# A change to a kernel

A Trainium2 kernel in raw Bass. Each change is traced through the code before it is run; then its result is given, and at the end why.

## The inputs

From the reference program:

~~~python
kernel_name = 'mk_conv_seq_d2_conv_nchw384_r4_236d52'
~~~

The reference program's inputs, by name, type and shape:

~~~text
x: float32 [32, 96, 16, 16]
L0_conv_qkv_w: float32 [96, 288]
L0_conv_qkv_b: float32 [288]
L0_conv_proj_w: float32 [96, 96]
L0_conv_proj_b: float32 [96]
L0_conv_rel_bias: float32 [225, 12]
L0_conv_norm1_g: float32 [96]
L0_conv_norm1_b: float32 [96]
L0_conv_norm2_g: float32 [96]
L0_conv_norm2_b: float32 [96]
L0_conv_fc1_w: float32 [96, 384]
L0_conv_fc1_b: float32 [384]
L0_conv_fc2_w: float32 [384, 96]
L0_conv_fc2_b: float32 [96]
L1_conv_ln_g: float32 [96, 16, 16]
L1_conv_ln_b: float32 [96, 16, 16]
L1_conv_wq_p: float32 [8, 12, 12]
L1_conv_bq_p: float32 [8, 12]
L1_conv_wq_d: float32 [96, 1, 3, 3]
L1_conv_bq_d: float32 [96]
L1_conv_wk_p: float32 [8, 12, 12]
L1_conv_bk_p: float32 [8, 12]
L1_conv_wk_d: float32 [96, 1, 3, 3]
L1_conv_bk_d: float32 [96]
L1_conv_wv_p: float32 [8, 12, 12]
L1_conv_bv_p: float32 [8, 12]
L1_conv_wv_d: float32 [96, 1, 3, 3]
L1_conv_bv_d: float32 [96]
L1_conv_alpha: float32 [8]
L1_conv_w_f: float32 [96, 96]
L1_conv_b_f: float32 [96]
~~~

## The kernel

This version passes the check below. Parts that the changes do not touch are left out, as marked.

~~~python
from contextlib import ExitStack
import numpy as np
import concourse.bass as bass
from concourse import mybir
ALU = mybir.AluOpType
ACT = mybir.ActivationFunctionType
AX_X = mybir.AxisListType.X
F32 = mybir.dt.float32
B, C, H, W = 32, 96, 16, 16
N = H * W
HEADS, HD = 12, 8
WS, SS = 8, 4
WN = WS * WS
GROUP = 4
NG = HEADS // GROUP
PAIRS = 2
HP = HEADS // 2
SC = HEADS * WN
VC = HD + 1
HID = 4 * C
HT = HID // 128
REL = 2 * WS - 1
NH2, HC = 8, 12
SET_HEADS = 3
SET = SET_HEADS * HC
SETS = -(-NH2 // SET_HEADS)
EPS = 1e-5
SCALE = HD ** -0.5
PADW = W + 2
SIDE = 3
TAPS = SIDE * SIDE
STACK = SIDE * SET + SIDE + 1
ROWS = H * PADW
CHUNK = 2 * N
BLOCKED = -1e30
def need(engine, semaphore, count):
    if isinstance(count, int) and count <= 0:
        return
    engine.wait_ge(semaphore, count)
def led_image_loop(engine, step, tail=1, between=None):
    step(-2, -1, 0)
    if between:
        between()
    step(-1, -1, 1)
    image_loop(engine, step, tail)
def image_loop(engine, step, tail=1, lead=1, between=None, start=0):
    for half in range(lead):
        for par in range(2):
            if half * 2 + par >= start:
                step(half * 2 + par, half, par)
        if between:
            between(half)
    with engine.Fori(lead, B // 2 - tail) as i:
        step(i * 2, i, 0)
        step(i * 2 + 1, i, 1)
    for half in range(B // 2 - tail, B // 2):
        step(half * 2, half, 0)
        step(half * 2 + 1, half, 1)
def real(t):
    return not isinstance(t, int) or 0 <= t < B
def past(t):
    return isinstance(t, int) and t >= B
def is_image(t, other):
    return isinstance(t, int) and t == other
def build(nc, a, debug=None):
    ctx = ExitStack()
    with ctx:
        def sb(name, shape, dt=F32):
            return ctx.enter_context(nc.sbuf_tensor(name, shape, dt))
        def sem(name):
            return ctx.enter_context(nc.semaphore(name))
# ... lines 72 to 87 left out
        if debug == 1:
            dump(nc, sem, stream, a["out"])
            return
        mixed = sb("mixed", [C, B * N])
        stats = sb("stats", [C, B, 6])
        with ExitStack() as p2:
            mlp(nc, p2, sem, stream, mixed, stats, center, average, w)
        if debug == 2:
            dump(nc, sem, mixed, a["out"])
            return
        with ExitStack() as p3:
            channel_attention(nc, p3, sem, mixed, stats, ident, average, w, a["c_stack_ones"], a["out"])
def dump(nc, sem, stream, out):
    done = sem("dumped")
    with nc.Block() as block:
        @block.sync
        def _(sp):
            for t in range(B):
                sp.dma_start(out[t].rearrange("c h w -> c (h w)"), stream[:, t * N:(t + 1) * N]).then_inc(done, 16)
            sp.wait_ge(done, 16 * B)
def grid(ap, width=W):
    return ap.rearrange("p (r c) -> p r c", c=width)
def windows(ap):
    return ap.rearrange("p (a w r c) -> p a w r c", a=2, w=2, r=WS)
def weight_loads(a, w):
    def column(name, k=0, n=C):
        return a[name][k * n:(k + 1) * n].rearrange("(c a) -> c a", a=1)
# ... lines 115 to 127 left out
    for k, n in enumerate("qkv"):
# ... lines 129 to 133 left out
        for name, flat in (("point_b", a[f"L1_conv_b{n}_p"].rearrange("h (c a) -> (h c) a", a=1)),
                           ("taps", a[f"L1_conv_w{n}_d"].rearrange("c a i j -> c (a i j)")),
                           ("taps_b", a[f"L1_conv_b{n}_d"].rearrange("(c a) -> c a", a=1))):
            for g in range(SETS):
                count = min(SET, C - g * SET)
                loads.append((w[name][k * SET:k * SET + count, g] if name == "taps" else
                              w[name][k * SET:k * SET + count, g:g + 1], flat[g * SET:g * SET + count]))
    loads += [(w["alpha"][h * HC:(h + 1) * HC, :],
               a["L1_conv_alpha"][h:h + 1].rearrange("(b a) -> b a", a=1).to_broadcast((HC, 1))) for h in range(NH2)]
    return loads
def window_attention(nc, ctx, a, sem, stream, ident, center, average, w_late, weights_in, zeroed_points):
    def sb(name, shape, dt=F32):
        return ctx.enter_context(nc.sbuf_tensor(name, shape, dt))
    def bank(name, count=1):
        return ctx.enter_context(nc.psum_tensor(name, [128, count, 512], F32))
# ... lines 149 to 163 left out
    eps = sb("eps", [C, 1])
    rstd = sb("rstd", [C, N])
    normed = sb("normed", [C, 2 * PAIRS, 2, WN])
    q_sb = sb("q_sb", [C, N])
# ... lines 168 to 195 left out
    s = {n: sem(n) for n in (
        "rolled", "centred_ready", "squares_ready", "var_ready", "log_ready", "rstd_ready", "normed_ready",
        "q_ready", "k_ready", "q_copied", "k_copied", "v_ready", "v_copied",
        "scores_ready", "biased", "peak_ready", "shifted", "probs_ready", "turned", "turned_copied",
        "pv_ready", "recip_ready", "heads_ready", "ot_ready", "ot_copied", "proj_ready", "residual_done")}
    FIRST, SECOND = 9, 4
    LEAD = 3
# ... lines 203 to 205 left out
    def _(sp):
        def column(name):
            return a[name].rearrange("(c a) -> c a", a=1)
        first = ((center[:, :], a["c_center"]), (average[:, :], a["c_average"]), (w_in[:, :], a["L0_conv_qkv_w"]),
                 (cols[:, 0:1], column("L0_conv_norm1_g")), (cols[:, 1:2], column("L0_conv_norm1_b")),
                 *((cols[:, 2 + k:3 + k], a["L0_conv_qkv_b"][k * C:(k + 1) * C].rearrange("(c a) -> c a", a=1))
                   for k in range(3)),
                 (head_mask[:, :], a["c_head_mask"]))
        second = ((shift_mask[:, :, :], a["c_shift_mask"]), (ident[:, :], a["c_ident"]),
                  (w_proj[:, :], a["L0_conv_proj_w"]), (cols[:, 5:6], column("L0_conv_proj_b")))
        assert (len(first), len(second)) == (FIRST, SECOND)
        late = weight_loads(a, w_late)
        def step(t, half, par):
            need(sp, s["rolled"], (t - 1) * 3)
            xt = x[bass.ds(t, 1)] if not isinstance(t, int) else x[t:t + 1]
            xt = xt.rearrange("a c h w -> c (a h w)")
            sp.dma_start(x_in[:, par, 0:N - SS * W], xt[:, SS * W:N]).then_inc(x_landed[par], 16)
            sp.dma_start(x_in[:, par, N - SS * W:N], xt[:, 0:SS * W]).then_inc(x_landed[par], 16)
        def after_pair(half):
            if half == 0:
                sp.wait_ge(zeroed_points, 4)
            for dst, src in late[half::LEAD]:
                sp.dma_start(dst, src).then_inc(weights_in, 16)
        for dst, src in first:
            sp.dma_start(dst, src).then_inc(consts_in, 16)
        step(0, 0, 0)
        step(1, 0, 1)
        for dst, src in second:
            sp.dma_start(dst, src).then_inc(second_in, 16)
        table = a["L0_conv_rel_bias"]
        for upper in range(2):
            for y in range(WS):
                runs = bass.AP(table.tensor, y * REL * HEADS, [[HEADS, WS], [REL * HEADS, WS], [1, WS * HEADS]])
                at = upper * WN + y * WS
                sp.dma_start(rel_rows[at:at + WS, :, :].rearrange("p (r c) h -> p r (c h)", r=WS),
                             runs).then_inc(rel_in, 16)
        image_loop(sp, step, lead=LEAD, between=after_pair, start=2)
        sp.wait_ge(weights_in, 16 * len(late))
    @block.gpsimd
    def _(pool):
        nc.gpsimd.memset(w_late["point"][:, :, :], 0.0).then_inc(zeroed_points, 1)
        nc.gpsimd.memset(w_late["taps"][:, :, :], 0.0).then_inc(zeroed_points, 1)
        nc.gpsimd.memset(w_late["point_b"][:, :], 0.0).then_inc(zeroed_points, 1)
        nc.gpsimd.memset(w_late["taps_b"][:, :], 0.0).then_inc(zeroed_points, 1)
        nc.gpsimd.memset(v_blocks[:, :, :, :, :, :, :], 0.0).then_inc(zeroed, 1)
        nc.gpsimd.memset(eps[:, :], EPS).then_inc(zeroed, 1)
        pool.wait_ge(zeroed, 2)
        for e in range(2):
            for par in range(2):
                nc.gpsimd.memset(v_blocks[64 * e:64 * e + 64, par, :, :, :, e, HD:VC], 1.0).then_inc(zeroed, 1)
        def subtract_peak(t, p):
            u = t * 2 + p
            pool.wait_ge(s["peak_ready"], u + 1)
            sc = scores[:, p, :].rearrange("p (h m) -> p h m", m=WN)
            nc.gpsimd.tensor_tensor(sc, sc, peak[:, p, :].unsqueeze(2).to_broadcast((128, HEADS, WN)),
                                    ALU.subtract).then_inc(s["shifted"], 1)
        def step(t, half, par):
            subtract_peak(t, 0)
            subtract_peak(t, 1)
        image_loop(pool, step)
    @block.scalar
    def _(act):
        def square(t):
            act.wait_ge(s["centred_ready"], t + 1)
            need(act, s["var_ready"], t)
            nc.scalar.activation(squares[:, :], centred, ACT.Square).then_inc(s["squares_ready"], 1)
        def inverse_deviation(t):
            act.wait_ge(s["var_ready"], t + 1)
            need(act, s["rstd_ready"], t)
            nc.scalar.activation(log_var[:, :], ps_var, ACT.Ln, bias=eps[:, 0:1]).then_inc(s["log_ready"], 1)
            act.wait_ge(s["log_ready"], t + 1)
            need(act, s["normed_ready"], t)
            nc.scalar.activation(rstd[:, :], log_var[:, :], ACT.Exp, scale=-0.5).then_inc(s["rstd_ready"], 1)
        def copy_q(t):
            act.wait_ge(s["q_ready"], t + 1)
            need(act, s["scores_ready"], t * 2)
            nc.scalar.activation(q_sb[:, :], ps_q, ACT.Identity, bias=b_q[:, 0:1], scale=SCALE).then_inc(s["q_copied"], 1)
        def copy_v(t, par):
            act.wait_ge(s["v_ready"], t + 1)
            need(act, s["pv_ready"], (t - 1) * 2)
            for e in range(2):
                src = ps_v[64 * e:64 * e + 64].rearrange("p w (q e d) -> p w q e d", q=HP, e=2)
                for p in range(PAIRS):
                    nc.scalar.copy(v_blocks[64 * e:64 * e + 64, par, p, 0:HP, :, e, 0:HD],
                                   src[:, 2 * p:2 * p + 2, :, e, :].rearrange("p w q d -> p q w d")).then_inc(s["v_copied"], 1)
        def exponent(t, p):
            act.wait_ge(s["shifted"], t * 2 + p + 1)
            nc.scalar.activation(scores[:, p, :], scores[:, p, :], ACT.Exp).then_inc(s["probs_ready"], 1)
        def copy_turned(t, p):
            u = t * 2 + p
            act.wait_ge(s["turned"], u + 1)
            need(act, s["pv_ready"], u)
            nc.scalar.copy(probs_t[:, :], ps_probs[:, :, :].rearrange("p k c -> p (k c)")[:, 0:SC]).then_inc(s["turned_copied"], 1)
        def copy_ot(t, p, par):
            act.wait_ge(s["ot_ready"], t * 2 + p + 1)
            need(act, s["proj_ready"], t - 1)
            nc.scalar.copy(out_t[:, par, p * 2 * WN:(p + 1) * 2 * WN], ps_ot).then_inc(s["ot_copied"], 1)
# ... lines 303 to 305 left out
        def step(t, half, par):
            if real(t):
                copy_ot(t, 0, par)
            if real(t + 2):
                square(t + 2)
            if real(t):
                copy_turned(t, 1)
            if real(t + 2):
                inverse_deviation(t + 2)
            if real(t + 1):
                exponent(t + 1, 0)
            if real(t):
                copy_ot(t, 1, par)
            if real(t + 2):
                copy_q(t + 2)
            if real(t + 1):
                copy_turned(t + 1, 0)
            if real(t + 2):
                copy_v(t + 2, par)
            if real(t + 1):
                exponent(t + 1, 1)
        led_image_loop(act, step)
    @block.vector
    def _(dve):
        dve.wait_ge(consts_in, 16 * FIRST)
        nc.vector.tensor_scalar(w_qkv[:, :], w_in[:, :], cols[:, 0:1], None, ALU.mult).then_inc(set_up, 1)
        dve.wait_ge(pe_set, 3)
        nc.vector.tensor_tensor(b_q[:, :], ps_a[0:C, 0, 0:1], cols[:, 2:3], ALU.add).then_inc(set_up, 1)
        nc.vector.tensor_tensor(b_k[:, :], ps_a[0:C, 0, 1:2], cols[:, 3:4], ALU.add).then_inc(set_up, 1)
        nc.vector.tensor_tensor(b_v[:, :], ps_a[0:C, 0, 2:3], cols[:, 4:5], ALU.add).then_inc(set_up, 1)
        dve.wait_ge(set_up, 3)
        nc.vector.tensor_scalar(b_q[:, :], b_q[:, :], SCALE, None, ALU.mult).then_inc(set_up, 1)
        def set_up_rest():
            dve.wait_ge(second_in, 16 * SECOND)
# ... lines 340 to 348 left out
        def roll(t, half, par):
            dve.wait_ge(x_landed[par], (half + 1) * 32)
            src = grid(x_in[:, par, :])
            dst = windows(stream[:, bass.ds(t * N, N)])
            for w, c0, n, at in ((0, 0, WS, SS), (1, 0, SS, WS + SS), (1, SS, SS, 0)):
                nc.vector.tensor_copy(dst[:, :, w, :, c0:c0 + n],
                                      src[:, :, at:at + n].rearrange("p (a r) c -> p a r c", a=2)).then_inc(s["rolled"], 1)
        def normalise(t):
            dve.wait_ge(s["rstd_ready"], t + 1)
            need(dve, s["v_ready"], t)
            def twice(ap):
                return ap.rearrange("p (w m) -> p w m", m=WN).unsqueeze(2).to_broadcast((C, 2 * PAIRS, 2, WN))
            nc.vector.tensor_tensor(normed[:, :, :, :], twice(centred), twice(rstd[:, :]),
                                    ALU.mult).then_inc(s["normed_ready"], 1)
        def copy_k(t):
            dve.wait_ge(s["k_ready"], t + 1)
            need(dve, s["scores_ready"], t * 2)
            for j in range(GROUP):
                nc.vector.tensor_scalar(k_blocks[:, j, :], ps_k, b_k[:, 0:1], head_mask[:, j:j + 1],
                                        ALU.add, ALU.mult).then_inc(s["k_copied"], 1)
        def add_bias(t, p):
            u = t * 2 + p
# ... lines 371 to 379 left out
        def weigh_heads(t, p):
# ... lines 381 to 389 left out
            for w in range(2):
                rows = slice(64 * w, 64 * w + 64)
                r = recip[rows, :].rearrange("p (q e) -> p q e", e=2).unsqueeze(3).to_broadcast((64, HP, 2, HD))
                nc.vector.tensor_tensor(heads_out[rows, :].rearrange("p (q e d) -> p q e d", q=HP, e=2),
                                        ps_pv[rows, :, w, :, 0:HD], r, ALU.mult).then_inc(s["heads_ready"], 1)
        def add_residual(t):
            dve.wait_ge(s["proj_ready"], t + 1)
            dst = stream[:, bass.ds(t * N, N)]
            nc.vector.scalar_tensor_tensor(out=dst, in0=ps_proj, scalar=b_proj[:, 0:1], in1=dst,
                                           op0=ALU.add, op1=ALU.add).then_inc(s["residual_done"], 1)
        def step(t, half, par):
            if real(t + 1):
                add_bias(t + 1, 0)
            if real(t - 1):
                add_residual(t - 1)
            if real(t + 3):
                roll(t + 3, half + 1 + par, 1 - par)
            if real(t + 2):
                normalise(t + 2)
            if real(t):
                weigh_heads(t, 1)
            if real(t + 1):
                add_bias(t + 1, 1)
            if real(t + 2):
                copy_k(t + 2)
            if real(t + 1):
                weigh_heads(t + 1, 0)
        roll(0, 0, 0)
        led_image_loop(dve, step, tail=2, between=set_up_rest)
        add_residual(B - 1)
    @block.tensor
    def _(pe):
# ... lines 422 to 426 left out
        def fold_v():
            pe.wait_ge(second_in, 16 * SECOND)
            nc.tensor.matmul(ps_out[0:C, 0, 0:1], w_proj[:, :], b_v[:, 0:1], start=True, stop=True).then_inc(pe_set, 1)
            pe.wait_ge(set_up, 8)
        def centre(t):
            pe.wait_ge(s["rolled"], (t + 1) * 3)
            need(pe, s["k_copied"], t * GROUP)
            nc.tensor.matmul(centred, center[:, :], stream[:, bass.ds(t * N, N)],
                             start=True, stop=True).then_inc(s["centred_ready"], 1)
        def spread(t):
            pe.wait_ge(s["squares_ready"], t + 1)
            nc.tensor.matmul(ps_var, average[:, :], squares[:, :], start=True, stop=True).then_inc(s["var_ready"], 1)
        def make_q_k(t):
            pe.wait_ge(s["normed_ready"], t + 1)
            need(pe, s["turned_copied"], (t - 1) * 2)
            nc.tensor.matmul(ps_q, w_qkv[:, 0:C], normed[:, :, 0, :], start=True, stop=True,
                             skip_group_check=True).then_inc(s["q_ready"], 1)
            nc.tensor.matmul(ps_k, w_qkv[:, C:2 * C], normed[:, :, 0, :], start=True, stop=True).then_inc(s["k_ready"], 1)
        def make_v(t):
            pe.wait_ge(s["normed_ready"], t + 1)
            need(pe, s["residual_done"], t - 2)
            for w in range(2 * PAIRS):
                twice = normed[:, w, :, :].rearrange("p e m -> p (e m)")
                mm = nc.tensor.matmul(ps_v[:, w, :], twice, w_qkv[:, 2 * C:3 * C], start=True, stop=True,
                                      skip_group_check=True)
            mm.then_inc(s["v_ready"], 1)
        def score(t, p):
            u = t * 2 + p
            pe.wait_ge(s["q_copied"], t + 1)
            pe.wait_ge(s["k_copied"], (t + 1) * GROUP)
            need(pe, s["biased"], u)
            for g in range(NG):
                ch = slice(32 * g, 32 * g + 32)
                for w in range(2):
                    tokens = slice((2 * p + w) * WN, (2 * p + w + 1) * WN)
                    q, k = q_sb[ch, tokens], k_blocks[ch, :, tokens]
                    mm = nc.tensor.matmul(ps_scores[64 * w:64 * w + 64, g, 0:GROUP * WN], q, k, start=True, stop=True)
            mm.then_inc(s["scores_ready"], 1)
        def turn(t, p):
            u = t * 2 + p
            pe.wait_ge(s["probs_ready"], u + 1)
            need(pe, s["turned_copied"], u)
            for q in range(HP):
                if q == 4:
                    pe.wait_ge(s["q_copied"], min(t + 2, B) if isinstance(t, int) else t + 2)
                mm = nc.tensor.transpose(ps_probs[:, q // 4, (q % 4) * 128:(q % 4 + 1) * 128],
                                         scores[:, p, q * 128:(q + 1) * 128], ident[:, :])
            mm.then_inc(s["turned"], 1)
        def weigh(t, p, par):
            u = t * 2 + p
            pe.wait_ge(s["turned_copied"], u + 1)
            pe.wait_ge(s["v_copied"], (t + 1) * 4)
            need(pe, s["ot_copied"], u)
            for q in range(HP):
                mm = nc.tensor.matmul(ps_out[:, 0, q * 4 * VC:(q + 3) * 4 * VC], probs_t[:, q * 128:(q + 1) * 128],
                                      v_blocks[:, par, p, q:q + 3, :, :, :].rearrange("p q w e c -> p (q w e c)"),
                                      start=True, stop=True, skip_group_check=True)
            mm.then_inc(s["pv_ready"], 1)
        def turn_heads(t, p):
            u = t * 2 + p
            pe.wait_ge(s["heads_ready"], (u + 1) * 2)
            nc.tensor.transpose(ps_ot, heads_out[:, :], ident[:, :]).then_inc(s["ot_ready"], 1)
        def project(t, par, vs):
            pe.wait_ge(s["ot_copied"], (t + 1) * 2)
            pe.wait_ge(s["v_copied"], vs * 4)
            nc.tensor.matmul(ps_proj, w_proj[:, :], out_t[:, par, :], start=True, stop=True).then_inc(s["proj_ready"], 1)
        def step(t, half, par):
            if real(t):
                turn_heads(t, 0)
            if real(t + 2):
                centre(t + 2)
            if real(t):
                turn(t, 1)
            if real(t - 1):
                project(t - 1, 1 - par, B if is_image(t, B - 1) else t + 2)
            if real(t + 2):
                spread(t + 2)
            if real(t):
                weigh(t, 1, par)
            if real(t + 1):
                score(t + 1, 1)
            if real(t):
                turn_heads(t, 1)
            if real(t + 2):
                make_q_k(t + 2)
            if real(t + 1):
                turn(t + 1, 0)
            if real(t + 2):
                make_v(t + 2)
            if real(t + 1):
                weigh(t + 1, 0, 1 - par)
            if real(t + 2):
                score(t + 2, 0)
        led_image_loop(pe, step, between=fold_v)
        project(B - 1, 1, B)
def chunk_loop(engine, step):
    n = B * N // CHUNK
    step(0, 0, 0)
    step(1, 0, 1)
    with engine.Fori(1, n // 2 - 1) as i:
        step(i * 2, i, 0)
        step(i * 2 + 1, i, 1)
    step(n - 2, n // 2 - 1, 0)
    step(n - 1, n // 2 - 1, 1)
def mlp(nc, ctx, sem, stream, mixed, stats, center, average, w):
    CHUNKS = B * N // CHUNK
    def sb(name, shape, dt=F32):
        return ctx.enter_context(nc.sbuf_tensor(name, shape, dt))
    with ExitStack() as norm:
        ps_centred = norm.enter_context(nc.psum_tensor("ps_centred", [128, 2, CHUNK], F32))
        ps_var = norm.enter_context(nc.psum_tensor("ps_var2", [128, 2, CHUNK], F32))
        squares, log_var, rstd = (norm.enter_context(nc.sbuf_tensor(n, [C, 2, CHUNK], F32))
                                  for n in ("squares2", "log_var2", "rstd2"))
        eps = norm.enter_context(nc.sbuf_tensor("eps2", [C, 1], F32))
        eps_set = sem("eps_set")
        s = {n: sem(n + "_2") for n in ("centred_ready", "squares_ready", "var_ready", "log_ready",
                                        "rstd_ready", "normed_ready")}
        with nc.Block() as block:
            @block.gpsimd
            def _(pool):
                nc.gpsimd.memset(eps[:, :], EPS).then_inc(eps_set, 1)
            @block.tensor
            def _(pe):
                def centre(k, par):
                    need(pe, s["normed_ready"], k - 1)
                    nc.tensor.matmul(ps_centred[0:C, par, :], center[:, :], stream[:, bass.ds(k * CHUNK, CHUNK)],
                                     start=True, stop=True).then_inc(s["centred_ready"], 1)
                def spread(k, par):
                    pe.wait_ge(s["squares_ready"], k + 1)
                    need(pe, s["log_ready"], k - 1)
                    nc.tensor.matmul(ps_var[0:C, par, :], average[:, :], squares[:, par, :],
                                     start=True, stop=True).then_inc(s["var_ready"], 1)
                def step(k, half, par):
                    if not is_image(k, CHUNKS - 1):
                        centre(k + 1, 1 - par)
                    spread(k, par)
                centre(0, 0)
                chunk_loop(pe, step)
            @block.scalar
            def _(act):
                act.wait_ge(eps_set, 1)
                def square(k, par):
                    act.wait_ge(s["centred_ready"], k + 1)
                    need(act, s["var_ready"], k - 1)
                    nc.scalar.activation(squares[:, par, :], ps_centred[0:C, par, :],
                                         ACT.Square).then_inc(s["squares_ready"], 1)
                def step(k, half, par):
                    if not is_image(k, CHUNKS - 1):
                        square(k + 1, 1 - par)
                    act.wait_ge(s["var_ready"], k + 1)
                    need(act, s["rstd_ready"], k - 1)
                    nc.scalar.activation(log_var[:, par, :], ps_var[0:C, par, :], ACT.Ln,
                                         bias=eps[:, 0:1]).then_inc(s["log_ready"], 1)
                    act.wait_ge(s["log_ready"], k + 1)
                    need(act, s["normed_ready"], k - 1)
                    nc.scalar.activation(rstd[:, par, :], log_var[:, par, :], ACT.Exp,
                                         scale=-0.5).then_inc(s["rstd_ready"], 1)
                nc.scalar.preload_act_table_set("natural_log_exp_and_others")
                square(0, 0)
                chunk_loop(act, step)
            @block.vector
            def _(dve):
                def step(k, half, par):
                    dve.wait_ge(s["rstd_ready"], k + 1)
                    nc.vector.tensor_tensor(mixed[:, bass.ds(k * CHUNK, CHUNK)], ps_centred[0:C, par, :],
                                            rstd[:, par, :], ALU.mult).then_inc(s["normed_ready"], 1)
                chunk_loop(dve, step)
    fc1 = sb("fc1_scaled", [C, HID])
    fc1_b = sb("fc1_b_folded", [128, HT])
    summed = sb("summed", [C, 2, CHUNK])
    hidden = sb("hidden", [128, 2, HT, CHUNK])
    ps_hidden = ctx.enter_context(nc.psum_tensor("ps_hidden", [128, 2 * HT, CHUNK], F32))
    ps_y = ctx.enter_context(nc.psum_tensor("ps_y", [128, 2, CHUNK], F32))
    set_up = sem("set_up_mlp")
    pe_set = sem("pe_set_mlp")
    s = {n: sem(n) for n in ("hidden_ready", "gelu_ready", "y_ready", "sum_ready", "mixed_ready", "stats_ready")}
    QUARTERS = 4
    block = ctx.enter_context(nc.Block())
    @block.tensor
    def _(pe):
        for k in range(HT):
            nc.tensor.matmul(ps_y[:, 0, k:k + 1], w["fc1"][:, k * 128:(k + 1) * 128], w["norm2_b"][:, :],
                             start=True, stop=True, skip_group_check=True).then_inc(pe_set, 1)
        pe.wait_ge(set_up, 2)
        def up(k, par):
            need(pe, s["gelu_ready"], (k - 1) * HT)
            for h in range(HT):
                nc.tensor.matmul(ps_hidden[:, par * HT + h, :], fc1[:, h * 128:(h + 1) * 128],
                                 mixed[:, bass.ds(k * CHUNK, CHUNK)], start=True, stop=True).then_inc(s["hidden_ready"], 1)
        def down(k, par):
            need(pe, s["sum_ready"], k - 1)
            for h in range(HT):
                pe.wait_ge(s["gelu_ready"], k * HT + h + 1)
                mm = nc.tensor.matmul(ps_y[0:C, par, :], w["fc2"][:, h, :], hidden[:, par, h, :],
                                      start=(h == 0), stop=(h == HT - 1))
            mm.then_inc(s["y_ready"], 1)
        def step(k, half, par):
            if not is_image(k, CHUNKS - 1):
                up(k + 1, 1 - par)
            down(k, par)
        up(0, 0)
        chunk_loop(pe, step)
    @block.scalar
    def _(act):
        act.wait_ge(set_up, 2)
        def step(k, half, par):
            need(act, s["y_ready"], k - 1)
            for h in range(HT):
                act.wait_ge(s["hidden_ready"], k * HT + h + 1)
                nc.scalar.activation(hidden[:, par, h, :], ps_hidden[:, par * HT + h, :], ACT.Gelu,
                                     bias=fc1_b[:, h:h + 1]).then_inc(s["gelu_ready"], 1)
        chunk_loop(act, step)
    @block.vector
    def _(dve):
        nc.vector.tensor_scalar(fc1[:, :], w["fc1"][:, :], w["norm2_g"][:, 0:1], None, ALU.mult).then_inc(set_up, 1)
        dve.wait_ge(pe_set, HT)
        nc.vector.tensor_tensor(fc1_b[:, :], ps_y[:, 0, 0:HT], w["fc1_b"][:, :], ALU.add).then_inc(set_up, 1)
        def step(k, half, par):
            dve.wait_ge(s["y_ready"], k + 1)
            need(dve, s["mixed_ready"], (k - 1) * 2 * QUARTERS)
            nc.vector.scalar_tensor_tensor(out=summed[:, par, :], in0=ps_y[0:C, par, :], scalar=w["fc2_b"][:, 0:1],
                                           in1=stream[:, bass.ds(k * CHUNK, CHUNK)],
                                           op0=ALU.add, op1=ALU.add).then_inc(s["sum_ready"], 1)
            dve.wait_ge(s["sum_ready"], k + 1)
            for j in range(2):
                src = windows(summed[:, par, j * N:(j + 1) * N])
                dst = mixed[:, bass.ds(k * CHUNK + j * N, N)].rearrange("p (a r b c) -> p a r b c", a=4, r=SS, b=4)
                blocks, order = (slice(1, 4, 2), slice(0, 3, 2)), (slice(None), slice(None, None, -1))
                for top in range(2):
                    for left in range(2):
                        rows, cs = slice(top * SS, top * SS + SS), slice(left * SS, left * SS + SS)
                        nc.vector.tensor_copy(
                            dst[:, blocks[top], :, blocks[left], :].rearrange("p a r b c -> p a b r c"),
                            src[:, order[top], order[left], rows, cs]).then_inc(s["mixed_ready"], 1)
            for j in range(2):
                dve.wait_ge(s["mixed_ready"], k * 2 * QUARTERS + (j + 1) * QUARTERS)
                nc.vector.bn_stats(stats[:, bass.ds(k * 2 + j, 1), :], mixed[:, bass.ds(k * CHUNK + j * N, N)]).then_inc(s["stats_ready"], 1)
        chunk_loop(dve, step)
def channel_attention(nc, ctx, sem, mixed, stats, ident, average, w, stack_ones, out):
    def sb(name, shape, dt=F32):
        return ctx.enter_context(nc.sbuf_tensor(name, shape, dt))
    def bank(name, count=1):
        return ctx.enter_context(nc.psum_tensor(name, [128, count, 512], F32))
    moments = sb("moments", [C, B, 2])
    mean2 = sb("mean2", [C, B, 2])
    mean = sb("mean", [C, B])
    spread2 = sb("spread2", [C, B, 2])
    log_var = sb("log_var3", [C, B])
    eps = sb("eps3", [C, 1])
    products = sb("products", [3 * SET, SETS, SIDE, STACK])
    conv_w = sb("conv_w", [STACK, SETS, SIDE, 3 * SET])
    final_w = sb("final_w", [C, C])
    recip_alpha = sb("recip_alpha", [C, 1])
    moment = sb("moment", [C, 2])
    x_scaled = sb("x_scaled", [C, N])
    x_gained = sb("x_gained", [C, N])
    x_pad = sb("x_pad", [SETS * SET, 2, PADW, PADW])
    x_stack = sb("x_stack", [STACK, 2, SETS, ROWS])
    qkv = sb("qkv", [3 * SET, 2, SETS, N])
    v_sb = sb("v_sb", [C, 2, N])
    tokens = sb("tokens", [128, 2, 2, SETS * SET])
    logits = sb("logits", [C, C])
    peak = sb("peak3", [C, 1])
    neg_peak = sb("neg_peak", [C, 1])
    row_sum = sb("row_sum", [C, 1])
    recip_sum = sb("recip_sum", [C, 1])
# ... lines 693 to 695 left out
    padded_x = nc.dram_tensor("padded_x", (B, SETS * SET, PADW * PADW), F32, kind="Internal").ap()
# ... lines 697 to 722 left out
    SHIFT_LOADS, MOVES = SIDE, SETS
    def pads_zeroed(engine):
        engine.wait_ge(zeroed, 3)
    block = ctx.enter_context(nc.Block())
    @block.sync
    def _(sp):
        sp.dma_start(x_stack[SIDE * SET:STACK, :, :, :], stack_ones).then_inc(ones_in, 16)
        pads_zeroed(sp)
        def write(t, par):
            pads_zeroed(sp)
            sp.wait_ge(s["x_padded"], t + 1)
            sp.dma_start(padded_x[bass.ds(t, 1)].rearrange("a p m -> (a p) m"), x_pad[:, par, :, :].rearrange("p r c -> p (r c)")).then_inc(written[par], 16)
        def stack(t, half, par):
            pads_zeroed(sp)
            sp.wait_ge(written[par], (half + 1) * 16)
            need(sp, s["conv_ready"], (t - 1) * SETS)
            for i in range(SIDE):
                sp.dma_start(x_stack[i * SET:(i + 1) * SET, par, :, :],
                             padded_x[bass.ds(t, 1), :, i * PADW:i * PADW + ROWS].rearrange("a (s c) m -> (a c) s m", c=SET)
                             ).then_inc(stacked[par], 16)
        def store(t, par):
            pads_zeroed(sp)
            sp.wait_ge(s["y_ready"], t + 1)
            sp.dma_start(out[bass.ds(t, 1)].rearrange("a c h w -> c (a h w)"), y_sb[:, par, :]).then_inc(out_done[par], 16)
        write(0, 0)
        stack(0, 0, 0)
        write(1, 1)
        stack(1, 0, 1)
        write(2, 0)
        def step(t, half, par):
            if not past(t + 2):
                stack(t + 2, half + 1, par)
            if not past(t + 3):
                write(t + 3, 1 - par)
            if not is_image(t, 0):
                store(t - 1, 1 - par)
        image_loop(sp, step, tail=2)
        store(B - 1, 1)
        for par in range(2):
            sp.wait_ge(out_done[par], 16 * (B // 2))
    @block.gpsimd
    def _(pool):
        nc.gpsimd.memset(products[:, :, :, :], 0.0).then_inc(zeroed, 1)
        nc.gpsimd.memset(eps[:, :], EPS).then_inc(zeroed, 1)
        nc.gpsimd.memset(x_pad[:, :, :, :], 0.0).then_inc(zeroed, 1)
    @block.scalar
    def _(act):
        nc.scalar.preload_act_table_set("natural_log_exp_and_others")
        pads_zeroed(act)
        act.wait_ge(moments_set, 7)
        nc.scalar.activation(log_var[:, :], spread2[:, :, 0], ACT.Ln, scale=0.5, bias=eps[:, 0:1]).then_inc(log_set, 1)
        act.wait_ge(log_set, 1)
        nc.scalar.activation(moments[:, :, 0], log_var[:, :], ACT.Exp, scale=-0.5).then_inc(rstd_set, 1)
        act.wait_ge(moments_set, 8)
        def scale(t):
            pads_zeroed(act)
            need(act, s["scaled"], t)
            nc.scalar.copy(moment[:, :], moments[:, bass.ds(t, 1), :].rearrange("p a b -> p (a b)")).then_inc(s["moment_ready"], 1)
            pads_zeroed(act)
            act.wait_ge(s["moment_ready"], t + 1)
            need(act, s["gained"], t)
            nc.scalar.activation(x_scaled[:, :], mixed[:, bass.ds(t * N, N)], ACT.Identity, bias=moment[:, 1:2],
                                 scale=moment[:, 0:1]).then_inc(s["scaled"], 1)
        def pad_x(t, par):
            pads_zeroed(act)
            act.wait_ge(s["normed"], t + 1)
            nc.scalar.copy(x_pad[0:C, par, 1:H + 1, 1:W + 1], grid(mixed[:, bass.ds(t * N, N)])).then_inc(s["x_padded"], 1)
        def evacuate(t, half, par, g):
            act.wait_ge(s["conv_ready"], t * SETS + g + 1)
            need(act, s["tok_ready"], t - 1)
            need(act, v_moved[par], half * 16 * MOVES)
            nc.scalar.copy(qkv[:, par, g, :], ps_qkv[0:3 * SET, g, 0:N]).then_inc(s["evacuated"], 1)
        def move_v(t, par):
            act.wait_ge(s["evacuated"], (t + 1) * SETS)
            need(act, s["av_ready"], t - 1)
            for g in range(SETS):
                count = min(SET, C - g * SET)
                act.dma_start(v_sb[g * SET:g * SET + count, par, :],
                              qkv[2 * SET:2 * SET + count, par, g, :]).then_inc(v_moved[par], 16)
        def exponent(t):
            act.wait_ge(s["neg_ready"], t + 1)
            need(act, s["recip_ready"], t)
            nc.scalar.activation(logits[:, :], logits[:, :], ACT.Exp, bias=neg_peak[:, 0:1],
                                 accum_out=row_sum[:, 0:1]).then_inc(s["exp_ready"], 1)
        def copy_av(t):
            act.wait_ge(s["av_ready"], t + 1)
            need(act, s["final_ready"], t)
            nc.scalar.copy(av_sb[:, :], ps_av).then_inc(s["av_copied"], 1)
        scale(0)
        pad_x(0, 0)
        scale(1)
        pad_x(1, 1)
        for g in range(SETS):
            act.wait_ge(weights_turned, SIDE * (g + 1))
            nc.scalar.copy(conv_w[:, g, :, :], ps_qkv[0:STACK, g, 0:SIDE * 3 * SET].rearrange("p (j m) -> p j m", j=SIDE)).then_inc(weights_copied, 1)
        act.wait_ge(weights_turned, SIDE * SETS + 1)
        nc.scalar.copy(final_w[:, :], ps_gram).then_inc(weights_copied, 1)
        scale(2)
        pad_x(2, 0)
        scale(3)
        for g in range(SETS):
            evacuate(0, 0, 0, g)
        def step(t, half, par):
            if not is_image(t, 0):
                copy_av(t - 1)
            move_v(t, par)
            if not past(t + 3):
                pad_x(t + 3, 1 - par)
            if not past(t + 1):
                evacuate(t + 1, half + par, 1 - par, 0)
            if not past(t + 4):
                scale(t + 4)
            exponent(t)
            if not past(t + 1):
                evacuate(t + 1, half + par, 1 - par, 1)
                evacuate(t + 1, half + par, 1 - par, 2)
        image_loop(act, step, tail=2)
        copy_av(B - 1)
    @block.vector
    def _(dve):
        means, deviations = stats[:, :, 1::3], stats[:, :, 2::3]
        dve.wait_ge(moments_pe, 1)
        nc.vector.tensor_copy(mean2[:, :, :], ps_moments.rearrange("p (t e) -> p t e", e=2)).then_inc(moments_set, 1)
        dve.wait_ge(moments_set, 1)
        nc.vector.tensor_tensor(mean[:, :], mean2[:, :, 0], mean2[:, :, 1], ALU.add).then_inc(moments_set, 1)
        dve.wait_ge(moments_set, 2)
        nc.vector.tensor_scalar(mean[:, :], mean[:, :], 0.5, None, ALU.mult).then_inc(moments_set, 1)
        dve.wait_ge(moments_set, 3)
        nc.vector.tensor_tensor(mean2[:, :, :], means, mean[:, :].unsqueeze(2).to_broadcast((C, B, 2)),
                                ALU.subtract).then_inc(moments_set, 1)
        dve.wait_ge(moments_set, 4)
        nc.vector.tensor_tensor(spread2[:, :, :], mean2[:, :, :], mean2[:, :, :], ALU.mult).then_inc(moments_set, 1)
        dve.wait_ge(moments_set, 5)
        nc.vector.scalar_tensor_tensor(out=spread2[:, :, :], in0=deviations, scalar=2.0 / N, in1=spread2[:, :, :],
                                       op0=ALU.mult, op1=ALU.add).then_inc(moments_set, 1)
        dve.wait_ge(moments_pe, 2)
        nc.vector.tensor_reduce(spread2[:, :, 0], ps_moments.rearrange("p (t e) -> p t e", e=2), AX_X,
                                ALU.add).then_inc(moments_set, 1)
        dve.wait_ge(rstd_set, 1)
        nc.vector.scalar_tensor_tensor(out=moments[:, :, 1], in0=mean[:, :], scalar=-1.0, in1=moments[:, :, 0],
                                       op0=ALU.mult, op1=ALU.mult).then_inc(moments_set, 1)
        def affine(t, half, par):
            dve.wait_ge(s["scaled"], t + 1)
            need(dve, s["normed"], t)
            nc.vector.tensor_tensor(x_gained[:, :], x_scaled[:, :], w["ln_g"][:, :], ALU.mult).then_inc(s["gained"], 1)
            dve.wait_ge(s["gained"], t + 1)
            need(dve, written[par], half * 16)
            nc.vector.tensor_tensor(mixed[:, bass.ds(t * N, N)], x_gained[:, :], w["ln_b"][:, :],
                                    ALU.add).then_inc(s["normed"], 1)
        def copy_tokens(t):
            dve.wait_ge(s["tok_ready"], t + 1)
            need(dve, s["gram_ready"], t)
            for n in range(2):
                nc.vector.tensor_copy(tokens[:, n, :, :].rearrange("p k (s c) -> p s k c", s=SETS),
                                      ps_tok[:, n, :, :].rearrange("p s (k c) -> p s k c", k=2)).then_inc(s["tok_copied"], 1)
        def make_logits(t):
            dve.wait_ge(s["gram_ready"], t + 1)
            need(dve, s["attn_ready"], t)
            nc.vector.scalar_tensor_tensor(out=logits[:, :], in0=ps_gram, scalar=recip_alpha[:, 0:1],
                                           in1=w["block_mask"][:, :], op0=ALU.mult, op1=ALU.add).then_inc(s["logits_ready"], 1)
            dve.wait_ge(s["logits_ready"], t + 1)
            need(dve, s["neg_ready"], t)
            nc.vector.tensor_reduce(peak[:, :], logits[:, :], AX_X, ALU.max).then_inc(s["peak_ready"], 1)
            dve.wait_ge(s["peak_ready"], t + 1)
            need(dve, s["exp_ready"], t)
            nc.vector.tensor_scalar(neg_peak[:, :], peak[:, :], -1.0, None, ALU.mult).then_inc(s["neg_ready"], 1)
        def normalise(t):
            dve.wait_ge(s["exp_ready"], t + 1)
            nc.vector.reciprocal(recip_sum[:, :], row_sum[:, :]).then_inc(s["recip_ready"], 1)
            dve.wait_ge(s["recip_ready"], t + 1)
            need(dve, s["av_ready"], t)
            nc.vector.tensor_scalar(attn[:, :], logits[:, :], recip_sum[:, 0:1], None, ALU.mult).then_inc(s["attn_ready"], 1)
        def finish(t, half, par):
            dve.wait_ge(s["final_ready"], t + 1)
            need(dve, out_done[par], half * 16)
            nc.vector.scalar_tensor_tensor(out=y_sb[:, par, :], in0=ps_y, scalar=w["final_b"][:, 0:1],
                                           in1=mixed[:, bass.ds(t * N, N)], op0=ALU.add, op1=ALU.add).then_inc(s["y_ready"], 1)
        affine(0, 0, 0)
        dve.wait_ge(zeroed, 3)
        for g in range(SETS):
            taps = w["taps"][:, g, :].rearrange("p (i j) -> p j i", i=SIDE)
            nc.vector.tensor_tensor(products[:, g, :, 0:SIDE * SET].rearrange("p j (i c) -> p j i c", i=SIDE),
                                    w["point"][:, g, :].unsqueeze(1).unsqueeze(1).to_broadcast((3 * SET, SIDE, SIDE, SET)),
                                    taps.unsqueeze(3).to_broadcast((3 * SET, SIDE, SIDE, SET)),
                                    ALU.mult).then_inc(products_set, 1)
            nc.vector.tensor_scalar(products[:, g, :, SIDE * SET:SIDE * SET + SIDE], taps, w["point_b"][:, g:g + 1], None,
                                    ALU.mult).then_inc(products_set, 1)
            nc.vector.tensor_copy(products[:, g, 0, STACK - 1:STACK], w["taps_b"][:, g:g + 1]).then_inc(products_set, 1)
        affine(1, 0, 1)
        nc.vector.reciprocal(recip_alpha[:, :], w["alpha"][:, :]).then_inc(alpha_set, 1)
        affine(2, 1, 0)
        dve.wait_ge(alpha_set, 1)
        def step(t, half, par):
            if not past(t + 3):
                affine(t + 3, half + 1 + par, 1 - par)
            copy_tokens(t)
            if not is_image(t, 0):
                finish(t - 1, half if par else half - 1, 1 - par)
            make_logits(t)
            normalise(t)
        image_loop(dve, step, tail=2)
        finish(B - 1, B // 2 - 1, 1)
    @block.tensor
    def _(pe):
        nc.tensor.matmul(ps_moments, average[:, :], stats[:, :, 1::3], start=True, stop=True).then_inc(moments_pe, 1)
        pe.wait_ge(moments_set, 6)
        nc.tensor.matmul(ps_moments, average[:, :], spread2[:, :, :], start=True, stop=True).then_inc(moments_pe, 1)
        for g in range(SETS):
            pe.wait_ge(products_set, 3 * (g + 1))
            for j in range(SIDE):
                nc.tensor.transpose(ps_qkv[0:STACK, g, j * 3 * SET:(j + 1) * 3 * SET], products[:, g, j, :],
                                    ident[0:3 * SET, 0:3 * SET]).then_inc(weights_turned, 1)
        nc.tensor.transpose(ps_gram, w["final"][:, :], ident[0:C, 0:C]).then_inc(weights_turned, 1)
        pe.wait_ge(weights_copied, SETS + 1)
        pe.wait_ge(ones_in, 16)
        def convolve(t, half, par, g):
            pe.wait_ge(stacked[par], (half + 1) * 16 * SHIFT_LOADS)
            need(pe, s["evacuated"], (t - 1) * SETS + g + 1)
            for j in range(SIDE):
                mm = nc.tensor.matmul(ps_qkv[0:3 * SET, g, 0:N], conv_w[:, g, j, :],
                                      grid(x_stack[:, par, g, :], PADW)[:, :, j:j + W],
                                      start=(j == 0), stop=(j == SIDE - 1))
            mm.then_inc(s["conv_ready"], 1)
        def turn_tokens(t, par):
            need(pe, s["tok_copied"], t * 2)
            for g in range(SETS):
                pe.wait_ge(s["evacuated"], t * SETS + g + 1)
                for n in range(2):
                    mm = nc.tensor.transpose(ps_tok[:, n, g, :], qkv[0:2 * SET, par, g, n * 128:(n + 1) * 128],
                                             ident[0:2 * SET, 0:2 * SET])
            mm.then_inc(s["tok_ready"], 1)
        def gram(t):
            pe.wait_ge(s["tok_copied"], (t + 1) * 2)
            need(pe, s["logits_ready"], t)
            for n in range(2):
                mm = nc.tensor.matmul(ps_gram, tokens[:, n, 1, 0:C], tokens[:, n, 0, 0:C], start=(n == 0), stop=(n == 1))
            mm.then_inc(s["gram_ready"], 1)
        def attend(t, half, par):
            pe.wait_ge(s["attn_ready"], t + 1)
            pe.wait_ge(v_moved[par], (half + 1) * 16 * MOVES)
            need(pe, s["av_copied"], t)
            nc.tensor.matmul(ps_av, attn[:, :], v_sb[:, par, :], start=True, stop=True).then_inc(s["av_ready"], 1)
        def finalise(t):
            pe.wait_ge(s["av_copied"], t + 1)
            need(pe, s["y_ready"], t)
            nc.tensor.matmul(ps_y, final_w[:, :], av_sb[:, :], start=True, stop=True).then_inc(s["final_ready"], 1)
        for g in range(SETS):
            convolve(0, 0, 0, g)
        def step(t, half, par):
            turn_tokens(t, par)
            if not past(t + 1):
                convolve(t + 1, half + par, 1 - par, 0)
            if not is_image(t, 0):
                finalise(t - 1)
            gram(t)
            if not past(t + 1):
                convolve(t + 1, half + par, 1 - par, 1)
                convolve(t + 1, half + par, 1 - par, 2)
            attend(t, half, par)
        image_loop(pe, step, tail=2)
        finalise(B - 1)
_INS = ['x', 'L0_conv_qkv_w', 'L0_conv_qkv_b', 'L0_conv_proj_w', 'L0_conv_proj_b', 'L0_conv_rel_bias',
        'L0_conv_norm1_g', 'L0_conv_norm1_b', 'L0_conv_norm2_g', 'L0_conv_norm2_b', 'L0_conv_fc1_w',
        'L0_conv_fc1_b', 'L0_conv_fc2_w', 'L0_conv_fc2_b', 'L1_conv_ln_g', 'L1_conv_ln_b', 'L1_conv_wq_p',
        'L1_conv_bq_p', 'L1_conv_wq_d', 'L1_conv_bq_d', 'L1_conv_wk_p', 'L1_conv_bk_p', 'L1_conv_wk_d',
        'L1_conv_bk_d', 'L1_conv_wv_p', 'L1_conv_bv_p', 'L1_conv_wv_d', 'L1_conv_bv_d', 'L1_conv_alpha',
        'L1_conv_w_f', 'L1_conv_b_f']
def constants():
    f = np.float32
    head_mask = np.zeros((C, GROUP), f)
    for c in range(C):
        head_mask[c, (c // HD) % GROUP] = 1
    region = np.repeat([0, 1, 2], [H - WS, WS - SS, SS])
    label = region[:, None] * 3 + region[None, :]
    shift = np.zeros((2, WN, PAIRS, WN), f)
    for p in range(PAIRS):
        for w in range(2):
            win = label[p * WS:(p + 1) * WS, w * WS:(w + 1) * WS].reshape(-1)
            shift[w, :, p, :] = np.where(win[:, None] != win[None, :], -10.0, 0.0)
    head = np.arange(C) // HC
    ones = np.pad(np.ones((H, W), f), 1).reshape(-1)
    stack = np.stack([ones[i * PADW:i * PADW + ROWS] for i in range(SIDE)] + [np.ones(ROWS, f)])
    return {
        "c_stack_ones": np.ascontiguousarray(np.broadcast_to(stack[:, None, None], (SIDE + 1, 2, SETS, ROWS))),
        "c_ident": np.eye(128, dtype=f),
        "c_center": (np.eye(C) - 1.0 / C).astype(f),
        "c_average": np.full((C, C), 1.0 / C, f),
        "c_head_mask": head_mask,
        "c_shift_mask": shift.reshape(128, PAIRS, WN),
        "c_block_mask": np.where(head[:, None] == head[None, :], 0.0, BLOCKED).astype(f),
    }
def kernel(**inputs):
# ... lines 1015 to 1019 left out
    for name, v in {**given, **constants()}.items():
        arrays[f"in_{name}"] = v
        args[name] = nc.dram_tensor(f"in_{name}", v.shape, mybir.dt.from_np(v.dtype), kind="ExternalInput").ap()
    args["out"] = nc.dram_tensor("out_0", (B, C, H, W), F32, kind="ExternalOutput").ap()
# ... lines 1024 to 1027 left out
~~~

## The check

Each version is built for the chip and then run in the instruction-level simulator with its race detector on. The run must end, and the outputs must be finite and agree with the reference within bounds. A version can fail by a data race, a semaphore race, a deadlock, NaN or inf, wrong values, a read of memory that it has not written, or a refusal by the build. The simulator fills memory that was never written with NaN and refuses most reads of bytes that still belong to an earlier tile.

## Change 1, to the kernel above

~~~diff
--- before.py
+++ after.py
@@ -519,8 +519,7 @@
                 score(t + 2, 0)
         led_image_loop(pe, step, between=fold_v)
         project(B - 1, 1, B)
-def chunk_loop(engine, step):
-    n = B * N // CHUNK
+def chunk_loop(engine, n, step):
     step(0, 0, 0)
     step(1, 0, 1)
     with engine.Fori(1, n // 2 - 1) as i:
@@ -539,7 +538,7 @@
                                   for n in ("squares2", "log_var2", "rstd2"))
         eps = norm.enter_context(nc.sbuf_tensor("eps2", [C, 1], F32))
         eps_set = sem("eps_set")
-        s = {n: sem(n + "_2") for n in ("centred_ready", "squares_ready", "var_ready", "log_ready",
+        s = {n: sem(n + "_2") for n in ("centred_ready", "squares_ready", "centred_copied", "var_ready", "log_ready",
                                         "rstd_ready", "normed_ready")}
         with nc.Block() as block:
             @block.gpsimd
@@ -548,7 +547,7 @@
             @block.tensor
             def _(pe):
                 def centre(k, par):
-                    need(pe, s["normed_ready"], k - 1)
+                    need(pe, s["centred_copied"], k - 1)
                     nc.tensor.matmul(ps_centred[0:C, par, :], center[:, :], stream[:, bass.ds(k * CHUNK, CHUNK)],
                                      start=True, stop=True).then_inc(s["centred_ready"], 1)
                 def spread(k, par):
@@ -561,7 +560,7 @@
                         centre(k + 1, 1 - par)
                     spread(k, par)
                 centre(0, 0)
-                chunk_loop(pe, step)
+                chunk_loop(pe, CHUNKS, step)
             @block.scalar
             def _(act):
                 act.wait_ge(eps_set, 1)
@@ -583,14 +582,22 @@
                                          scale=-0.5).then_inc(s["rstd_ready"], 1)
                 nc.scalar.preload_act_table_set("natural_log_exp_and_others")
                 square(0, 0)
-                chunk_loop(act, step)
+                chunk_loop(act, CHUNKS, step)
             @block.vector
             def _(dve):
+                def copy_centred(k, par):
+                    dve.wait_ge(s["squares_ready"], k + 1)
+                    nc.vector.tensor_copy(mixed[:, bass.ds(k * CHUNK, CHUNK)],
+                                          ps_centred[0:C, par, :]).then_inc(s["centred_copied"], 1)
                 def step(k, half, par):
+                    if not is_image(k, CHUNKS - 1):
+                        copy_centred(k + 1, 1 - par)
                     dve.wait_ge(s["rstd_ready"], k + 1)
-                    nc.vector.tensor_tensor(mixed[:, bass.ds(k * CHUNK, CHUNK)], ps_centred[0:C, par, :],
-                                            rstd[:, par, :], ALU.mult).then_inc(s["normed_ready"], 1)
-                chunk_loop(dve, step)
+                    dve.wait_ge(s["centred_copied"], k + 1)
+                    chunk = mixed[:, bass.ds(k * CHUNK, CHUNK)]
+                    nc.vector.tensor_tensor(chunk, chunk, rstd[:, par, :], ALU.mult).then_inc(s["normed_ready"], 1)
+                copy_centred(0, 0)
+                chunk_loop(dve, CHUNKS, step)
     fc1 = sb("fc1_scaled", [C, HID])
     fc1_b = sb("fc1_b_folded", [128, HT])
     summed = sb("summed", [C, 2, CHUNK])
@@ -625,7 +632,7 @@
                 up(k + 1, 1 - par)
             down(k, par)
         up(0, 0)
-        chunk_loop(pe, step)
+        chunk_loop(pe, CHUNKS, step)
     @block.scalar
     def _(act):
         act.wait_ge(set_up, 2)
@@ -635,7 +642,7 @@
                 act.wait_ge(s["hidden_ready"], k * HT + h + 1)
                 nc.scalar.activation(hidden[:, par, h, :], ps_hidden[:, par * HT + h, :], ACT.Gelu,
                                      bias=fc1_b[:, h:h + 1]).then_inc(s["gelu_ready"], 1)
-        chunk_loop(act, step)
+        chunk_loop(act, CHUNKS, step)
     @block.vector
     def _(dve):
         nc.vector.tensor_scalar(fc1[:, :], w["fc1"][:, :], w["norm2_g"][:, 0:1], None, ALU.mult).then_inc(set_up, 1)
@@ -661,7 +668,7 @@
             for j in range(2):
                 dve.wait_ge(s["mixed_ready"], k * 2 * QUARTERS + (j + 1) * QUARTERS)
                 nc.vector.bn_stats(stats[:, bass.ds(k * 2 + j, 1), :], mixed[:, bass.ds(k * CHUNK + j * N, N)]).then_inc(s["stats_ready"], 1)
-        chunk_loop(dve, step)
+        chunk_loop(dve, CHUNKS, step)
 def channel_attention(nc, ctx, sem, mixed, stats, ident, average, w, stack_ones, out):
     def sb(name, shape, dt=F32):
         return ctx.enter_context(nc.sbuf_tensor(name, shape, dt))
@@ -826,8 +833,6 @@
             if not is_image(t, 0):
                 copy_av(t - 1)
             move_v(t, par)
-            if not past(t + 3):
-                pad_x(t + 3, 1 - par)
             if not past(t + 1):
                 evacuate(t + 1, half + par, 1 - par, 0)
             if not past(t + 4):
@@ -836,6 +841,8 @@
             if not past(t + 1):
                 evacuate(t + 1, half + par, 1 - par, 1)
                 evacuate(t + 1, half + par, 1 - par, 2)
+            if not past(t + 3):
+                pad_x(t + 3, 1 - par)
         image_loop(act, step, tail=2)
         copy_av(B - 1)
     @block.vector
@@ -913,13 +920,13 @@
         affine(2, 1, 0)
         dve.wait_ge(alpha_set, 1)
         def step(t, half, par):
+            copy_tokens(t)
+            make_logits(t)
+            normalise(t)
             if not past(t + 3):
                 affine(t + 3, half + 1 + par, 1 - par)
-            copy_tokens(t)
             if not is_image(t, 0):
                 finish(t - 1, half if par else half - 1, 1 - par)
-            make_logits(t)
-            normalise(t)
         image_loop(dve, step, tail=2)
         finish(B - 1, B // 2 - 1, 1)
     @block.tensor
@@ -970,16 +977,18 @@
             convolve(0, 0, 0, g)
         def step(t, half, par):
             turn_tokens(t, par)
+            if not is_image(t, 0):
+                attend(t - 1, half if par else half - 1, 1 - par)
             if not past(t + 1):
                 convolve(t + 1, half + par, 1 - par, 0)
-            if not is_image(t, 0):
-                finalise(t - 1)
             gram(t)
             if not past(t + 1):
                 convolve(t + 1, half + par, 1 - par, 1)
                 convolve(t + 1, half + par, 1 - par, 2)
-            attend(t, half, par)
+            if not is_image(t, 0):
+                finalise(t - 1)
         image_loop(pe, step, tail=2)
+        attend(B - 1, B // 2 - 1, 1)
         finalise(B - 1)
 _INS = ['x', 'L0_conv_qkv_w', 'L0_conv_qkv_b', 'L0_conv_proj_w', 'L0_conv_proj_b', 'L0_conv_rel_bias',
         'L0_conv_norm1_g', 'L0_conv_norm1_b', 'L0_conv_norm2_g', 'L0_conv_norm2_b', 'L0_conv_fc1_w',
~~~

### Trace

1. The diff in order.
   - `chunk_loop(engine, n, step)`: the trip count becomes an argument, and all six callers pass `CHUNKS`.
   - `s` in the norm part of `mlp` gains `centred_copied` (semaphore `centred_copied_2`).
   - PE `centre` in the norm part waits on `centred_copied` in place of `normed_ready`.
   - DVE in the norm part gets `copy_centred`, which copies `ps_centred` into `mixed`. The multiply then runs in place on `mixed`, and `copy_centred(0, 0)` leads the loop.
   - `channel_attention`, ACT `step`: `pad_x(t + 3)` moves to the end.
   - DVE `step`: `copy_tokens`, `make_logits`, `normalise` move ahead of `affine(t + 3)` and `finish(t - 1)`.
   - PE `step`: attend becomes `attend(t - 1)` after `turn_tokens(t)`, `finalise(t - 1)` goes last, and `attend(B - 1, B // 2 - 1, 1)` is added at the tail.

2. The chunk count. `CHUNKS = B * N // CHUNK` = 32*256/512 = 16, the same as the removed `n`. Steps 0, 1, then `Fori(1, 7)` gives k = 2..13, then 14 and 15. The name is defined at the head of `mlp`, so both the norm closures and the later ones see it. Closed.

3. Is `ps_centred` reused too early? It has two 2 KiB banks, chosen by parity. `centre(k)` needs `centred_copied` >= k-1, so the copy of chunk k-2 is complete. That copy itself waited `dve.wait_ge(s["squares_ready"], k + 1)` for its chunk, so the ACT read of that bank is complete too. For k = 2 the count is 1, met by `copy_centred(0, 0)`. For k = 15 it is 14, met by the copy of chunk 13. The copy and the square of one chunk, both on one bank, are ordered by `squares_ready`; the opposite bank does not collide. The Trainium skill's PSUM page asks for guarding by bank and quadrant, and these waits do that.

4. Is the copied data read stale? The multiply waits `dve.wait_ge(s["centred_copied"], k + 1)`. DVE writes that semaphore in order: before step k's multiply the copies 0..k+1 have been issued, and k+1 increments of an in-order stream cover chunk k. The operands of the multiply are both fp32 SBUF starting at partition 0, and output equals input exactly. `copy_centred` is a PSUM read with an SBUF write, legal on VectorE.

5. Can the norm part stall? For k = 0: PE runs `centre(0)`, `centre(1)` (count 0), then `spread(0)`. ACT runs `square(0)`, `square(1)` (var count 0), then Ln and Exp of 0. DVE copies 0, copies 1, then waits `rstd_ready` >= 1, which ACT supplies. For k = 7: `centre(8)` needs 7 copies, issued by DVE step 5; `square(8)` needs `var_ready` 7, from `spread(6)`; Exp(7) needs `normed_ready` 6, from DVE step 5. At k = 15 the guard drops the next copy, square and centre together. No cycle here.

6. Now PE in `channel_attention`. `attend(t - 1)` needs `attn_ready` t, from `normalise(t - 1)` in DVE step t-1, and `v_moved` for t-1, from `move_v(t - 1)` in ACT step t-1. For t = 1 its half is 0 and parity 0; for t = 2, half 0, parity 1; both right. `finalise(t - 1)` waits `av_copied` t, which is `copy_av(t - 1)`, at the head of ACT step t, after `av_ready` t. `move_v(t)` needs `av_ready` t-1, from `attend(t - 2)`. At the tail, `attend(31)` then `finalise(31)` pair with `copy_av(B - 1)` and `finish(B - 1, ...)`. These close.

7. The DVE reorder: does anything that DVE now does before `affine(t + 3)` depend on something that needs that `affine`? `affine(t + 3)` increments `gained` to t+4 and `normed` to t+4. The readers of those are ACT's `scale` and `pad_x`.
   - `pad_x(t + 3)` waits `normed` >= t+4; it is now last in the ACT step, after `exponent(t)`.
   - `scale(t + 4)` contains `need(act, s["gained"], t)` with its own argument, so `gained` >= t+4. It was not moved: the printed ACT body has `scale(t + 4)` and then `exponent(t)`, and the diff shows neither altered.

8. By hand at t = 0. The DVE prologue ran `affine(0)`, `affine(1)`, `affine(2)`, so `gained` = 3. The ACT prologue ran `scale(0)` to `scale(3)`; `scale(3)` needed `gained` >= 3, which holds.
   - ACT step 0: `move_v(0)`, `evacuate(1, ..., 0)`, then `scale(4)`. Its first copy needs `scaled` >= 4, met by `scale(3)`. Its second instruction waits `gained` >= 4 and only `affine(3)` supplies that.
   - DVE step 0: `copy_tokens(0)` and `make_logits(0)` run (`neg_ready` becomes 1). `normalise(0)` begins `dve.wait_ge(s["exp_ready"], t + 1)`, that is >= 1. `affine(3)` stands after it.
   - `exp_ready` is incremented only by `exponent(0)`, which ACT issues after `scale(4)`.

9. Is there an escape? `Lead` step 0 is a literal-integer step, so `past(4)` is false and `scale(4)` is present. The waits sit in each engine's own instruction stream, and the Trainium skill's PSUM page calls the ScalarE and VectorE queues strict FIFO; ACT cannot reach `exponent(0)` past the wait, nor can DVE reach `affine(3)`. `gained` has no other incrementer. In the old order `affine(t + 3)` came first in the DVE step, so `gained` reached 4 before `normalise(0)`; the reorder removed that. The cycle is ACT `scale(4)` -> DVE `affine(3)` -> DVE `normalise(0)` -> ACT `exponent(0)` -> ACT `scale(4)`.

10. Remaining places. PE proceeds through step 0 as far as `convolve(1, ..., 2)`, then waits in step 1 for `evacuated` counts that ACT never reaches. SP in step 0 issues `stack(2)` and then waits in `write(3)` for `x_padded` 4, which `pad_x(3)` would raise. Neither breaks the cycle.

11. Weighing. The norm rewrite is sound on the printed lines, its legality included, and one extra semaphore is a small cost. The stall of step 8 comes at the first image of the last phase, on every schedule, and no race or wrong value was found on the way to it. The forecast is a deadlock between ScalarE and VectorE.

Verdict before the run: it deadlocks (chance of passing: 2 in 100).

### Result

The version deadlocked.

~~~text
DeadlockException: Deadlock detected!
simulate(): machine quiescent with 20 timeline(s) still parked — deadlock:
  core 0 I-2204: parked on SemWait { wait: SyncWait { sync_type: semaphore, id: 175, ant_name: Some("x_padded_3"), wait_mode: sem_ge_imm, wait_value: Some(4), wait_reg: None }, receive_overhead_ns: 0 }
  core 0 I-2413: parked on SemWait { wait: SyncWait { sync_type: semaphore, id: 173, ant_name: Some("gained_3"), wait_mode: sem_ge_imm, wait_value: Some(4), wait_reg: None }, receive_overhead_ns: 8 }
  core 0 I-2740: parked on SemWait { wait: SyncWait { sync_type: semaphore, id: 184, ant_name: Some("exp_ready_3"), wait_mode: sem_ge_imm, wait_value: Some(1), wait_reg: None }, receive_overhead_ns: 7 }
  core 0 I-3045: parked on SemWait { wait: SyncWait { sync_type: semaphore, id: 177, ant_name: Some("evacuated_3"), wait_mode: sem_ge_imm, wait_value: Some(5), wait_reg: None }, receive_overhead_ns: 29 }
[cut]
~~~

## Trying a fix

Steps 8 and 9 found it: `gained_3` >= 4 is ACT's wait in `scale(4)`, and `exp_ready_3` >= 1 is DVE's in `normalise(0)`. `x_padded_3` 4 and `evacuated_3` 5 follow. Issuing `exponent(t)` before `scale(t + 4)` breaks the cycle and keeps the new DVE order.

~~~diff
--- before.py
+++ after.py
@@ -836,7 +836,7 @@
             if not past(t + 1):
                 evacuate(t + 1, half + par, 1 - par, 0)
+            exponent(t)
             if not past(t + 4):
                 scale(t + 4)
-            exponent(t)
             if not past(t + 1):
                 evacuate(t + 1, half + par, 1 - par, 1)
~~~

`exponent(t)` needs `make_logits(t)`, whose `gram(t)` PE reaches without `scale(t + 4)`. `normalise(t)` then completes, `affine(t + 3)` raises `gained` to t + 4, and `scale(t + 4)` and `pad_x(t + 3)` follow. `affine(t + 3)` itself uses `scale(t + 3)` of the previous step. No count or space changes. The remaining risk is a hidden race around the moved `attend`, or in PSUM views on left-out lines; the printed waits appear to cover the buffers. Chance of passing: 91 in 100.

The patched version passed the check.

The run confirms that issuing `exponent(t)` before `scale(t + 4)` removes the cycle, and that no second fault shows in the simulator; the patched version was not run on a chip. The patch cures the fault and gives up having `scale(t + 4)` issued ahead of `exponent(t)`. By the printed waits, putting `affine(t + 3)` before `normalise(t)` would break the cycle too; that was not run. "`scale(t + 3)` of the previous step" fails at t = 0, where `scale(3)` is in ACT's prologue.

## Why change 1 failed

The deciding rule is in the code: each engine meets its waits in program order, so a call that raises a semaphore must not stand behind a wait that needs that increment first. The Trainium skill's PSUM page calls ScalarE and VectorE queues strict FIFO, so a chip would hang as well; that was not run on one. Before the change, `affine(t + 3)` stood first in the VectorE step and protected these lines.

The trace in hindsight. Steps 8 and 9 decided it and hold.

Step 7 is false in "The readers of those are ACT's `scale` and `pad_x`": VectorE's own `affine` waits on both too, through `dve.wait_ge(s["gained"], t + 1)` and `need(dve, s["normed"], t)`. The cycle does not depend on this. Step 4's "the copies 0..k+1 have been issued" fails at k = 15, where the guard leaves copies 0..15; the wait for 16 is still met.

Step 10's side waits are confirmed by the message: SP's in `write(3)`, and TensorE's in step 1, in `turn_tokens(1)`.

The norm part that steps 3 to 5 closed stands unchanged in the patched version, which passed. No deciding step rested on left-out lines.

To carry over. When a step's calls are reordered on one engine, list for each moved call the semaphore it raises, and check that no engine must pass a wait on it before reaching a call that, directly or through other engines, releases a wait now standing ahead of the moved call. Do it with prologue counts at the first trip, then for a general trip and the tail.
